# A change to a kernel

A Trainium2 kernel in raw Bass. Each change is traced through the code before it is run; then its result is given, and at the end why.

## The inputs

From the reference program:

~~~python
kernel_name = 'mk_xattn_seq_d2_seqx_r8_058e45'
~~~

The reference program's inputs, by name, type and shape:

~~~text
x: float32 [8, 256, 128]
ctx_1024: float32 [8, 512, 128]
mask_BxS2_bf1: bool [8, 512]
L0_xattn_swq: float32 [128, 128]
L0_xattn_sbq: float32 [128]
L0_xattn_swk: float32 [128, 128]
L0_xattn_sbk: float32 [128]
L0_xattn_swv: float32 [128, 128]
L0_xattn_sbv: float32 [128]
L0_xattn_swo: float32 [128, 128]
L0_xattn_sbo: float32 [128]
L0_xattn_cwq: float32 [128, 128]
L0_xattn_cbq: float32 [128]
L0_xattn_cwk: float32 [128, 128]
L0_xattn_cbk: float32 [128]
L0_xattn_cwv: float32 [128, 128]
L0_xattn_cbv: float32 [128]
L0_xattn_cwo: float32 [128, 128]
L0_xattn_cbo: float32 [128]
L0_xattn_w1: float32 [128, 512]
L0_xattn_b1: float32 [512]
L0_xattn_w2: float32 [512, 128]
L0_xattn_b2: float32 [128]
L0_xattn_g1: float32 [128]
L0_xattn_be1: float32 [128]
L0_xattn_g2: float32 [128]
L0_xattn_be2: float32 [128]
L0_xattn_g3: float32 [128]
L0_xattn_be3: float32 [128]
L1_xattn_Wq: float32 [128, 128]
L1_xattn_Wk: float32 [128, 128]
L1_xattn_Wv: float32 [128, 128]
L1_xattn_Wo: float32 [128, 128]
L1_xattn_g_q: float32 [128]
L1_xattn_g_c: float32 [128]
L1_xattn_g_out: float32 [128]
~~~

## The kernel

This version passes the check below. Parts that the changes do not touch are left out, as marked.

~~~python
from contextlib import ExitStack
import numpy as np
import concourse.bass as bass
from concourse import mybir
ALU = mybir.AluOpType
ACT = mybir.ActivationFunctionType
AX = mybir.AxisListType
F32 = mybir.dt.float32
BF16 = mybir.dt.bfloat16
U8 = mybir.dt.uint8
U32 = mybir.dt.uint32
B, LQ, LK, D, H, FF, WIN = 8, 256, 512, 128, 16, 512, 64
DH = D // H
P = 128
QT = LQ // P
CT_N = LK // P
BLK = WIN
NBLK = LQ // BLK
PAD = BLK
SCALE = float(DH) ** -0.5
NEG = -1.0e30
CAP = 1.0e20
TINY = 1.0e-30
LN_EPS, RMS_EPS = 1e-5, 1e-6
QUADS = H // 4
PAIRS = (3, 2, 1)
NG = sum(PAIRS)
HALF = P // 2
LOCAL = H // 2
ROW_X = DH * NG
ROW_0 = ROW_X + 3
ROW_M = HALF - 3
STACKS = 3
KEYS = (LQ, LK, LK)
TILES = (QUADS, H, H)
MAXT = (QT * QUADS, QT * H, QT * H)
UNITS = 3 * B
class Unit:
    def __init__(self, index):
        self.index = index
        self.stage, self.batch = divmod(index, B)
        self.parity, self.stack = index % 2, index % STACKS
def unit(index):
    return Unit(index) if 0 <= index < UNITS else None
ACT_SMALL = ("XC", "Q", "K", "V", "A", "T", "H")
DVE_SMALL = ("B", "M0", "M1", "D", "O", "F")
FIRST_STEP = "XC Q K"
SECOND_STEP = "XC Q B K X X V M0 X X"
SELF = "S XC B3 S raw Q M1 K X D P0 X A S P1 X M0 O S X V P2"
LAST_SELF = ("X S XC X B3 X S raw Q X M1 D X P0 X K X S A X X P1 X S X M0 X O X X V X P2 X")
CROSS_FFN = ("X S XC X S B3 X S raw Q X S K M1 X H P0a X S D X P0b F X S X S A P1a X S sq0 O X S P1b X S V sq1 X S "
             "M0 P2a X S T sq2 X S P2b X S S P3a S")
CROSS = ("X S XC X S B3 X S raw Q X S K M1 X S P0a X S D X S P0b X S A P1a X S O X S P1b X S V sq0 X S M0 P2a "
         "X S sq1 X S P2b X S T sq2 X S P3a")
LAST_STEP = "B3 raw D A O"
ALL = (0, 1, 2, 3)
SQUARES_OF = {"sq0": (0, 1), "sq1": (2, 3), "sq2": (4, 5)}
class Step:
    def __init__(self, i):
        self.i = i
        self.main, self.nxt, self.n, self.ahead = unit(i), unit(i + 1), unit(i + 2), unit(i + 3)
        self.far = unit(i + 4)
        self.before, self.old = unit(i - 1), unit(i - 2)
        self.ffn, self.ffn_old = (u if u is not None and u.stage == 1 else None for u in (unit(i - 2), unit(i - 3)))
        self.items = [item for item in self.all_items() if item[1] is not None]
    def order(self):
        if self.i < 0:
            return FIRST_STEP if self.i == -2 else SECOND_STEP
        if self.main is None:
            return LAST_STEP
        if self.main.stage == 0:
            return SELF if self.nxt.stage == 0 else LAST_SELF
        return CROSS_FFN if self.ffn_old is not None else CROSS
    def unit_of(self, name):
        if name in ("XC", "Q", "K"):
            return self.n
        if name in ("V", "M0"):
            return self.nxt
        if name == "M1":
            return self.main
        if name in ("D", "A", "O"):
            return self.before
        if name == "B":
            return unit(0)
        return self.ffn if name == "T" else self.ffn_old
    def all_items(self):
        tile = pair = 0
        for name in self.order().split():
            if name == "S":
                yield "scores", self.main, tile
                tile += 1
            elif name == "X":
                yield "maxima", self.nxt, pair
                pair += 1
            elif name == "raw":
                yield "raw", self.before, None
            elif name in SQUARES_OF:
                far = self.far
                yield "squares", far if far is not None and far.stage == 2 else None, SQUARES_OF[name]
            elif name == "B3":
                known = self.before is not None
                yield "values", self.before, (3, ALL if known and self.before.stage == 0 else (2, 3))
            elif name[0] == "P":
                yield "values", self.main, (int(name[1]), {"": ALL, "a": (0, 1), "b": (2, 3)}[name[2:]])
            else:
                yield "act" if name in ACT_SMALL else "dve", self.unit_of(name), name
STEPS = [Step(i) for i in range(-2, UNITS + 1)]
def ring_places():
    act, dve = {}, {}
    for s in STEPS:
        for kind, u, what in s.items:
            if kind == "scores":
                act["S", u.index, what] = len(act)
            elif kind == "maxima":
                dve["X", u.index, 2 * what] = len(dve)
                dve["X", u.index, 2 * what + 1] = len(dve)
            elif kind == "act":
                act[what, u.index] = len(act)
            elif kind == "dve":
                dve[what, u.index] = len(dve)
    return act, dve
ACT_AT, DVE_AT = ring_places()
ACT_RING, DVE_RING = 2, 3
def values_before(u, quad=0, chunk=0):
    done = sum(4 if i < B else 8 for i in range(u.index))
    return done + (quad if u.stage == 0 else 2 * quad + chunk // 2)
def values_after(u):
    return values_before(u) + (4 if u.stage == 0 else 8)
STACK_LOADS = 16 * 4
def mask_loads(u):
    return 32 * ((u.index - u.stack) // STACKS - (2 * B + (u.stack - 2 * B) % STACKS - u.stack) // STACKS + 1)
def two_layer_kernel(nc, a, out):
    with ExitStack() as ctx:
        def sb(name, shape, dt=F32):
            return ctx.enter_context(nc.sbuf_tensor(name, shape, dt))
        def sem(name):
            return ctx.enter_context(nc.semaphore(name))
        aps = ctx.enter_context(nc.psum_tensor("aps", [P, ACT_RING, 1024], F32))
        dps = ctx.enter_context(nc.psum_tensor("dps", [P, DVE_RING, 512], F32))
        pv = ctx.enter_context(nc.psum_tensor("pv", [P, 512], F32))
        kst = [sb(f"kst{i}", [P, LOCAL, LK], BF16) for i in range(STACKS)]
        qst = [sb(f"qst{i}", [P, LOCAL, LQ], BF16) for i in range(STACKS)]
        probs = sb("probs", [P, QUADS, 4 * 1024])
        vp = [sb(f"vp{i}", [P, 4, H, 32]) for i in range(2)]
        xs = sb("xs", [P, B, QT, D])
        xn = sb("xn", [P, QT, D])
        cin = [sb(f"cin{i}", [P, CT_N, D]) for i in range(2)]
        cn = sb("cn", [P, CT_N, D])
        xc = [sb(f"xc{i}", [P, PAD + LQ + LK]) for i in range(2)]
        qf, kf = sb("qf", [P, LQ]), sb("kf", [P, LK])
        qr, kr = sb("qr", [P, LQ]), sb("kr", [P, LK])
        qs, ks = sb("qs", [P, 3, LQ], BF16), sb("ks", [P, 3, LK], BF16)
        negmax = sb("negmax", [P, QT, H])
        mcap = [sb(f"mcap{i}", [P, QT, H // 2]) for i in range(2)]
        mrest = [sb(f"mrest{i}", [P, QT, H // 2]) for i in range(2)]
        msplit = [sb(f"msplit{i}", [P, QT, P], BF16) for i in range(2)]
        mT = [sb(f"mT{i}", [3 * H // 2, LQ], BF16) for i in range(2)]
        raw = sb("raw", [P, 512])
        den, rden = sb("den", [P, 4, 8]), sb("rden", [P, 4, 8])
        att = sb("att", [P, QT, D])
        attT = sb("attT", [P, LQ])
        xb = sb("xb", [P, QT, D])
        nsq, nsum, nms, nrs = sb("nsq", [P, D]), sb("nsum", [P, 6]), sb("nms", [P, 6]), sb("nrs", [P, 6])
        minushalf, spare = sb("minushalf", [P, 8]), sb("spare", [P, 8])
        x2, x2b = sb("x2", [P, QT, D]), [sb(f"x2b{i}", [P, QT, D]) for i in range(2)]
        x2T = sb("x2T", [P, LQ])
        hT = sb("hT", [P, FF // P, LQ])
        class Norm:
            def __init__(self, name):
                self.y, self.z, self.zg = (sb(name + end, [P, QT, D]) for end in ("_y", "_z", "_zg"))
                self.bst, self.bag = sb(name + "_bst", [P, QT, 6]), sb(name + "_bag", [P, QT, 2])
                self.sq, self.ysum = sb(name + "_sq", [P, D]), sb(name + "_ysum", [P, QT])
                self.ms, self.rs = sb(name + "_ms", [P, QT]), sb(name + "_rs", [P, QT])
                self.summed, self.stats = sem(name + "_summed"), sem(name + "_stats")
                self.root, self.normed, self.scaled = sem(name + "_root"), sem(name + "_normed"), sem(name + "_scaled")
        attn_norm, ffn_norm = Norm("attn"), Norm("ffn")
        ident = sb("ident", [P, P])
        identb = sb("identb", [P, P], BF16)
        band = sb("band", [P, P], BF16)
        pick = sb("pick", [P, 72])
        win = sb("win", [P, 9, P])
        w = {f"v{s}": win[:, 3 * s + 2, :] for s in range(2)}
        w["v2"] = sb("w2v", [P, P])[:, :]
        w.update({n + str(s): sb(f"w{s}{n}", [P, P])[:, :] for s in range(3) for n in "qk"})
        wo = sb("wo", [P, 3, D])
        w1, w2 = sb("w1", [P, FF]), sb("w2", [P, FF // P, D])
        cols = sb("cols", [P, 12])
        qk_cols = sb("qk_cols", [P, 4])
        bvb = sb("bvb", [P, 2, P])
        zero = sb("zero", [P, P])
        bo2 = [sb(f"bo2{s}", [P, D]) for s in range(2)]
        rows = sb("rows", [P, 10, D])
        bob = [rows[:, s, :] for s in range(2)]
        b2b = rows[:, 2, :]
        gam = [rows[:, 3 + i, :] for i in range(4)]
        bet = [rows[:, 7 + i, :] for i in range(3)]
        kmu = sb("kmu", [B, LK], U8)
        kmask = sb("kmask", [B, LK], BF16)
        qd = nc.dram_tensor("q_parts", [P, NG, LQ], BF16).ap()
        kd = nc.dram_tensor("k_parts", [P, NG, LK], BF16).ap()
        kmd = nc.dram_tensor("key_mask_rows", [B, LK], BF16).ap()
        qd_rows = qd.rearrange("(h d) g q -> (d g) h q", d=DH)
        kd_rows = kd.rearrange("(h d) g q -> (d g) h q", d=DH)
        x_first, first_loaded = sem("x_first"), sem("first_loaded")
        consts_loaded, x_loaded = sem("consts_loaded"), sem("x_loaded")
        stack_zeroed = [sem(f"stack_zeroed{i}") for i in range(STACKS)]
        stack_rows = [sem(f"stack_rows{i}") for i in range(STACKS)]
        mask_rows = [sem(f"mask_rows{i}") for i in range(STACKS)]
        zeros_loaded = [sem(f"zeros_loaded{i}") for i in range(STACKS)]
        mask_loaded, mask_made, mask_stored = sem("mask_loaded"), sem("mask_made"), sem("mask_stored")
# ... lines 211 to 214 left out
        ctx_loaded = [sem("ctx_loaded0"), sem("ctx_loaded1")]
        squares_summed, means_made, inputs_normed = sem("squares_summed"), sem("means_made"), sem("inputs_normed")
        act_filled, act_emptied = sem("act_filled"), sem("act_emptied")
        dve_filled, dve_emptied = sem("dve_filled"), sem("dve_emptied")
# ... lines 219 to 228 left out
        SQUARES = QT + CT_N
        def alone(eng):
            eng.sem_inc(waits_passed, 1)
        def rows_in(g, first, last):
            return slice(HALF * g + first, HALF * g + last)
        def halves(t):
            return t.rearrange("p t (g l) -> p t g l", g=2)
        def by_halves(weights):
            return weights.rearrange("p (a b e) -> p b a e", b=2, e=2 * DH)
        def as_halves(weights):
            return weights.rearrange("p (b a e) -> p b a e", b=2, a=QUADS)
        def ctx_loads(u):
            return 16 * ((u.index - B) // 2 + 1)
        def in_cross(u):
            return u.index - B
        def in_last(u):
            return u.index - 2 * B
        def load_rows(eng, i):
# ... lines 247 to 261 left out
        def first_loads():
            yield win[:, :, :], a["w_in"]
            yield cols[:, :], a["columns"]
            for g in range(2):
                yield (qk_cols[rows_in(g, 0, HALF), :],
                       a["columns"][:, 0:4].rearrange("(a b e) n -> a b e n", b=2, e=2 * DH)[:, g, :, :])
        def const_loads():
            yield identb[:, :], a["c_identb"]
            yield band[:, :], a["c_mask_q"][:, 1, :]
            yield wo[:, :, :], a["w_out"]
            yield pick[:, :], a["c_pick"]
            yield rows[:, :, :], a["vectors"].rearrange("(o v) d -> o v d", o=1).to_broadcast([P, 10, D])
            yield w1[:, :], a["L0_xattn_w1"]
            yield w2[:, :, :], a["L0_xattn_w2"].rearrange("(f p) d -> p f d", p=P)
        FIRST = 16 * len(list(first_loads()))
        CONSTS = 16 * len(list(const_loads()))
        STACK_ROWS = 16 * 10
        @block.sync
        def _(sp):
# ... lines 281 to 288 left out
            def load_context(u):
                if u.index >= B + 2:
                    if u.stage == 1 or u.index - 2 < 2 * B:
                        sp.wait_ge(act_filled, ACT_AT["XC", u.index - 2] + 1)
                    else:
                        sp.wait_ge(inputs_normed, in_last(u) - 1)
                sp.dma_start(cin[u.parity][:, :, :], a["ctx_1024"][u.batch].rearrange("(t p) d -> p t d", p=P)
                             ).then_inc(ctx_loaded[u.parity], 16)
            def store_q(n):
                if n.index > 0:
                    sp.wait_ge(stacks_loaded, STACK_LOADS * n.index)
                sp.wait_ge(q_steps, 3 * n.index + 3)
                at = 0
                for count in PAIRS:
                    sp.dma_start(qd[:, at:at + count, :], qs[:, 0:count, :]).then_inc(q_stored, 16)
                    at += count
            def store_k(n):
                nk = KEYS[n.stage]
                sp.wait_ge(k_steps, 3 * n.index + 3)
                at = 0
                for part, count in enumerate(PAIRS):
                    sp.dma_start(kd[:, at:at + count, 0:nk], ks[:, part:part + 1, 0:nk].to_broadcast([P, count, nk])
                                 ).then_inc(k_stored, 16)
                    at += count
            def load_mask(n):
                if n.index >= STACKS:
                    old = unit(n.index - STACKS)
                    sp.wait_ge(act_filled, ACT_AT["S", old.index, TILES[old.stage] - 1] + 1)
                for g in range(2):
                    extra = kst[n.stack][rows_in(g, ROW_X, ROW_0), :, :]
                    if n.stage == 1 and n.batch < STACKS:
                        sp.dma_start(extra, a["c_zeros"]).then_inc(zeros_loaded[n.stack], 16)
                    elif n.stage == 2:
                        src = kmd[n.batch].rearrange("(o p k) -> o p k", o=1, p=1)
                        sp.dma_start(extra[0:1, :, :], src.to_broadcast([1, LOCAL, LK])
                                     ).then_inc(mask_rows[n.stack], 16)
# ... lines 325 to 338 left out
            def store_out(u):
                sp.wait_ge(attn_norm.scaled, u.index + 1)
                sp.dma_start(out[u.batch].rearrange("(t p) d -> p t d", p=P), attn_norm.zg[:, :, :]
                             ).then_inc(out_stored, 16)
            def load_maxima(u, half):
                mine = slice(LOCAL // 2 * half, LOCAL // 2 * half + LOCAL // 2)
                sp.wait_ge(dve_emptied, DVE_AT[f"M{half}", u.index] + 1)
                for g in range(2):
                    sp.dma_start(qst[u.stack][rows_in(g, ROW_M, HALF), mine, :], mT[half][12 * g:12 * g + 12, :]
                                 ).then_inc(mrows_loaded[half], 16)
            for s in STEPS:
# ... lines 350 to 355 left out
                if s.i == 2:
                    sp.wait_ge(mask_made, 1)
                    sp.dma_start(kmd, kmask[:, :]).then_inc(mask_stored, 16)
                if s.main is not None:
                    load_maxima(s.main, 1)
                if s.far is not None and s.far.stage > 0:
                    load_context(s.far)
                if s.n is not None:
# ... lines 364 to 367 left out
                    store_k(s.n)
                early = s.main is None or s.main.stage > 0
                if s.n is not None and early:
                    load_stacks(s.n)
                if s.nxt is not None:
                    load_maxima(s.nxt, 0)
                if s.n is not None and not early:
                    load_stacks(s.n)
                if s.old is not None and s.old.stage == 2:
                    store_out(s.old)
            store_out(unit(UNITS - 1))
            sp.wait_ge(out_stored, 16 * B)
        @block.tensor
        def _(pe):
            pe.wait_ge(x_first, 32)
            def act_entry(*key):
                at = ACT_AT[key]
                if at >= ACT_RING:
                    pe.wait_ge(act_emptied, at - ACT_RING + 1)
                return aps[:, at % ACT_RING, :]
            def dve_entry(*key):
                at = DVE_AT[key]
                if at >= DVE_RING:
                    pe.wait_ge(dve_emptied, at - DVE_RING + 1)
                return dps[:, at % DVE_RING, :]
            def one_hot(g):
                return identb[rows_in(g, 0, HALF), HALF * g:HALF * g + BLK]
# ... lines 395 to 423 left out
            def max_scores(u, n):
                if n == 0:
# ... lines 426 to 428 left out
                    if u.index < STACKS:
                        pe.wait_ge(stack_rows[u.stack], STACK_ROWS)
                    if u.stage == 1 and u.batch < STACKS:
                        pe.wait_ge(zeros_loaded[u.stack], 32)
                tile, four = n // 2 % QT, n // 4
# ... lines 434 to 456 left out
                        mm = nc.tensor.matmul(dve_entry("X", u.index, n + g),
                                              q[rows_in(g, 0, ROW_M), four, tile * P:(tile + 1) * P],
                                              k[rows_in(g, 0, ROW_M), four, :], start=True, stop=True)
                        mm.then_inc(dve_filled, 1)
            def weighted_values(u, quad, chunks):
# ... lines 462 to 467 left out
                for c in chunks:
                    for j in range(4):
# ... lines 470 to 473 left out
                        dst = region * LQ + (c * BLK if u.stage == 0 else 0)
                        mm = nc.tensor.matmul(pv[32 * j:32 * j + 32, dst:dst + n], vp[u.parity][:, c, 4 * quad + j, :],
                                              probs[:, quad, src:src + n], start=(quad == 0 and c == 0),
                                              stop=(quad == QUADS - 1 and c == 3), skip_group_check=True)
                mm.then_inc(pv_done, 1)
            def act_small(name, u):
                dst = act_entry(name, u.index)
                s = u.stage
                x, ct = xc[u.parity][:, 0:PAD + LQ], xc[u.parity][:, PAD + LQ:]
                if name == "XC":
                    if s == 2:
                        pe.wait_ge(inputs_normed, in_last(u) + 1)
                    elif s == 1:
                        pe.wait_ge(x_ready, u.index - B + 1)
                        pe.wait_ge(ctx_loaded[u.parity], ctx_loads(u))
                    elif u.index == 2:
                        pe.wait_ge(x_loaded, 16)
                    for t in range(QT):
                        src = xn[:, t, :] if s == 2 else xs[:, u.batch, t, :]
                        mm = nc.tensor.transpose(dst[:, t * P:(t + 1) * P], src, ident[:, :])
                    if s > 0:
                        for t in range(CT_N):
                            src = cn[:, t, :] if s == 2 else cin[u.parity][:, t, :]
                            mm = nc.tensor.transpose(dst[:, LQ + t * P:LQ + (t + 1) * P], src, ident[:, :])
                elif name == "Q":
                    if u.index == 0:
                        pe.wait_ge(first_loaded, FIRST)
                        pe.wait_ge(qk_weights, 6)
                    pe.wait_ge(act_emptied, ACT_AT["XC", u.index] + 1)
                    mm = nc.tensor.matmul(dst[:, 0:LQ], w[f"q{s}"], x[:, PAD:], start=True, stop=True)
                elif name == "K":
                    pe.wait_ge(act_emptied, ACT_AT["XC", u.index] + 1)
                    mm = nc.tensor.matmul(dst[:, 0:KEYS[s]], w[f"k{s}"], x[:, PAD:] if s == 0 else ct,
                                          start=True, stop=True)
                elif name == "V":
                    if u.index == 0:
                        pe.wait_ge(pads_set, 2)
                        pe.wait_ge(v_weights, 1)
                    pe.wait_ge(act_emptied, ACT_AT["XC", u.index] + 1)
                    for c in range(4):
                        src = x[:, c * BLK:c * BLK + P] if s == 0 else ct[:, c * P:(c + 1) * P]
# ... lines 515 to 529 left out
            def dve_small(name, u):
# ... lines 531 to 538 left out
                elif name == "D":
                    pe.wait_ge(raw_copied, u.index + 1)
                    for t in range(QT):
                        for r in range(2):
                            at = (2 * t + r) * 72
                            mm = nc.tensor.matmul(dst[:, at:at + 72], raw[:, r * LQ + t * P:r * LQ + (t + 1) * P],
                                                  pick[:, :], start=True, stop=True)
                elif name == "O":
                    pe.wait_ge(act_emptied, ACT_AT["A", u.index] + 1)
                    for t in range(QT):
                        mm = nc.tensor.matmul(dst[:, t * D:(t + 1) * D], attT[:, t * P:(t + 1) * P], wo[:, s, :],
                                              start=True, stop=True)
                elif name in ("M0", "M1"):
                    half = int(name[1])
                    pe.wait_ge(m_steps[half], 5 * u.index + 5)
# ... lines 554 to 563 left out
            for s in STEPS:
                for kind, u, what in s.items:
# ... lines 566 to 569 left out
                    elif kind == "values":
                        weighted_values(u, *what)
                    elif kind == "act":
                        act_small(what, u)
                    elif kind == "dve":
                        dve_small(what, u)
        @block.scalar
        def _(act):
            act.wait_ge(power_set, 1)
            nc.scalar.copy(spare[:, :], minushalf[:, :])
            act.wait_ge(stack_zeroed[0], 2)
            load_rows(act, 0)
            act.wait_ge(first_loaded, FIRST)
            def entry(*key):
                act.wait_ge(act_filled, ACT_AT[key] + 1)
                return aps[:, ACT_AT[key] % ACT_RING, :]
            def exponentials(u, t):
                src = entry("S", u.index, t)
                quad, part = (t, 0) if u.stage == 0 else (t // 4, t % 4)
                if part % 2 == 0 and u.index > 0:
                    old = unit(u.index - 1)
                    act.wait_ge(pv_done, values_before(old, quad, 0 if old.stage == 0 else 2 if u.stage == 0 else part) + 1)
                nc.scalar.activation(probs[:, quad, part * 1024:(part + 1) * 1024], src, ACT.Exp, scale=SCALE
                                     ).then_inc(act_emptied, 1)
            def take(name, u):
                s = u.stage
                src = entry(name, u.index)
                if name == "XC":
                    n = LQ if s == 0 else LQ + LK
                    nc.scalar.copy(xc[u.parity][:, PAD:PAD + n], src[:, 0:n]).then_inc(act_emptied, 1)
                elif name in ("Q", "K"):
                    n = LQ if name == "Q" else KEYS[s]
                    dst, parts, steps, stored = (qf, qs, q_steps, q_stored) if name == "Q" else (kf, ks, k_steps, k_stored)
                    if u.index > 0:
                        act.wait_ge(steps, 3 * u.index)
                        act.wait_ge(stored, 48 * u.index)
                    for to in (dst[:, 0:n], parts[:, 0, 0:n]):
                        if s == 2:
                            ins = nc.scalar.copy(to, src[:, 0:n])
                        else:
                            col = 2 * s + (name == "K")
                            ins = nc.scalar.activation(to, src[:, 0:n], ACT.Identity, bias=qk_cols[:, col:col + 1])
                    ins.then_inc(act_emptied, 1)
                elif name == "V":
                    if u.index < 2:
                        act.wait_ge(values_set, 2)
                    else:
                        act.wait_ge(pv_done, values_after(unit(u.index - 2)))
                    for gg in range(2):
                        first = 4 * gg
                        ins = nc.scalar.copy(
                            vp[u.parity][:, :, :, :].rearrange("p c (r h) e -> p (c r) h e", r=2)
                            [:, :, first:first + 4, 16 * gg:16 * gg + DH],
                            src[:, 0:512].rearrange("p (c r h d) -> p (c r) h d", c=4, r=2, d=DH)
                            [:, :, first:first + 4, :])
                    ins.then_inc(act_emptied, 1)
                elif name == "A":
                    if u.index > 0:
                        act.wait_ge(dve_filled, DVE_AT["O", u.index - 1] + 1)
                    nc.scalar.copy(attT[:, :], src[:, 0:LQ]).then_inc(act_emptied, 1)
                elif name == "T":
                    nc.scalar.copy(x2T[:, :], src[:, 0:LQ]).then_inc(act_emptied, 1)
                elif name == "H":
                    if u.batch > 0:
                        act.wait_ge(dve_filled, DVE_AT["F", u.index - 1] + 1)
                    for f in range(FF // P):
                        ins = nc.scalar.activation(hT[:, f, :], src[:, f * LQ:(f + 1) * LQ], ACT.Gelu,
                                                   bias=cols[:, 6 + f:7 + f])
                    ins.then_inc(act_emptied, 1)
            def copy_raw(u):
                act.wait_ge(pv_done, values_after(u))
                if u.index > 0:
                    act.wait_ge(dve_filled, DVE_AT["D", u.index - 1] + 1)
                nc.scalar.copy(raw[:, :], pv[:, :]).then_inc(raw_copied, 1)
            def square_inputs(u, which):
                if which[0] == 0:
                    act.wait_ge(x_ready, u.index - B + 1)
                    act.wait_ge(ctx_loaded[u.parity], ctx_loads(u))
                    if u.batch > 0:
                        act.wait_ge(means_made, 2 * in_last(u))
                for k in which:
                    src = xs[:, u.batch, k, :] if k < QT else cin[u.parity][:, k - QT, :]
                    if in_last(u) * SQUARES + k > 0:
                        act.wait_ge(squares_summed, in_last(u) * SQUARES + k)
                    nc.scalar.activation(nsq[:, :], src, ACT.Square, accum_out=nsum[:, k:k + 1]
                                         ).then_inc(squares_summed, 1)
            for s in STEPS:
                for kind, u, what in s.items:
                    if kind == "scores":
                        exponentials(u, what)
                    elif kind == "act":
                        take(what, u)
                    elif kind == "raw":
                        copy_raw(u)
                    elif kind == "squares":
                        square_inputs(u, what)
        @block.vector
        def _(dve):
            nc.vector.memset(minushalf[:, :], -0.5).then_inc(power_set, 1)
            nc.vector.memset(zero[:, :], 0.0).then_inc(zero_set, 1)
            nc.vector.memset(kst[2][:, :, :].bitcast(U32), 0).then_inc(stack_zeroed[2], 1)
            nc.vector.memset(qst[2][:, :, :].bitcast(U32), 0).then_inc(stack_zeroed[2], 1)
            dve.wait_ge(first_loaded, FIRST)
            for s in range(3):
                for i, n in enumerate("qk"):
                    dst, src = as_halves(w[n + str(s)]), by_halves(win[:, 3 * s + i, :])
                    if s == 2:
                        ins = nc.vector.tensor_scalar(dst, src, cols[:, 4 + i:5 + i], None, ALU.mult)
                    else:
                        ins = nc.vector.tensor_copy(dst, src)
                    ins.then_inc(qk_weights, 1)
            nc.vector.tensor_scalar(w["v2"], win[:, 8, :], cols[:, 5:6], None, ALU.mult).then_inc(v_weights, 1)
            for i in range(2):
                nc.vector.memset(xc[i][:, 0:PAD], 0.0).then_inc(pads_set, 1)
            dve.wait_ge(zero_set, 1)
            for s in range(2):
                nc.vector.tensor_scalar(bvb[:, s, :], zero[:, :], cols[:, 10 + s:11 + s], None, ALU.add
                                        ).then_inc(bias_cols, 1)
            for i in range(2):
                nc.vector.memset(vp[i][:, :, :, :], 0.0).then_inc(zero_set, 1)
            for i in range(2):
                dve.wait_ge(zero_set, 2 + i)
                for gg in range(2):
                    for r in range(2):
                        heads = slice(4 * (2 * r + gg), 4 * (2 * r + gg) + 4)
                        ins = nc.vector.memset(vp[i][:, :, heads, 16 * gg + DH:16 * gg + 2 * DH], 1.0)
                ins.then_inc(values_set, 1)
            def make_key_mask():
                dve.wait_ge(mask_loaded, 16)
                nc.vector.tensor_scalar(kmask[:, :], kmu[:, :], -NEG, NEG, ALU.mult, ALU.add).then_inc(mask_made, 1)
            def entry(*key):
                dve.wait_ge(dve_filled, DVE_AT[key] + 1)
                return dps[:, DVE_AT[key] % DVE_RING, :]
# ... lines 703 to 716 left out
            def take(name, u):
                s = u.stage
                src = entry(name, u.index)
                if name == "B":
                    dve.wait_ge(consts_loaded, CONSTS)
                    nc.vector.tensor_tensor(bo2[0][:, :], src[:, 0:D], bob[0], ALU.add).then_inc(bias_made, 1)
                    nc.vector.tensor_tensor(bo2[1][:, :], src[:, D:2 * D], bob[1], ALU.add).then_inc(dve_emptied, 1)
                elif name == "D":
                    both = src[:, 0:4 * 72].rearrange("p (g c) -> p g c", g=4)
# ... lines 726 to 731 left out
                    nc.vector.tensor_tensor(
                        att[:, :, :].rearrange("p t (r h d) -> p (t r) h d", r=2, d=DH),
                        both[:, :, 0:64].rearrange("p g (h d) -> p g h d", d=DH),
                        rden[:, :, :].rearrange("p g (h o) -> p g h o", o=1).to_broadcast([P, 4, 8, DH]),
                        ALU.mult).then_inc(dve_emptied, 1)
                elif name in ("M0", "M1"):
                    half = int(name[1])
                    if u.index > 0:
                        dve.wait_ge(mrows_loaded[half], 32 * u.index)
                    nc.vector.tensor_copy(mT[half][:, :], src.bitcast(BF16)[0:3 * H // 2, 0:LQ]).then_inc(dve_emptied, 1)
                elif name in ("O", "F"):
                    chain, other = (attn_norm, xb) if name == "O" else (ffn_norm, x2b[u.parity])
                    count = u.index if name == "O" else in_cross(u)
                    if name == "O":
# ... lines 746 to 751 left out
                    nc.vector.tensor_tensor(chain.y[:, :, :].rearrange("p t d -> p (t d)"), src[:, 0:QT * D],
                                            other[:, :, :].rearrange("p t d -> p (t d)"), ALU.add
                                            ).then_inc(dve_emptied, 1)
                    dve.wait_ge(dve_emptied, DVE_AT[name, u.index] + 1)
                    for t in range(QT):
                        if s == 2:
                            nc.vector.tensor_tensor_reduce(chain.sq[:, :], chain.y[:, t, :], chain.y[:, t, :], 1.0, 0.0,
                                                           ALU.mult, ALU.add, chain.ysum[:, t:t + 1]
                                                           ).then_inc(chain.stats, 1)
                            if t < QT - 1:
                                dve.wait_ge(chain.stats, QT * count + t + 1)
                        else:
                            nc.vector.bn_stats(chain.bst[:, t, :], chain.y[:, t, :]).then_inc(chain.summed, 1)
                    if s < 2:
                        for t in range(QT):
                            dve.wait_ge(chain.summed, QT * count + t + 1)
                            alone(dve)
                            nc.vector.bn_aggr(chain.bag[:, t, :], chain.bst[:, t, :]).then_inc(chain.stats, 1)
            for s in STEPS:
                if s.i == 1:
                    make_key_mask()
                for kind, u, what in s.items:
                    if kind == "maxima":
                        maximum(u, 2 * what)
                        maximum(u, 2 * what + 1)
                    elif kind == "dve":
                        take(what, u)
        @block.gpsimd
        def _(pool):
            for i in range(2):
                nc.gpsimd.memset(kst[i][:, :, :].bitcast(U32), 0).then_inc(stack_zeroed[i], 1)
                nc.gpsimd.memset(qst[i][:, :, :].bitcast(U32), 0).then_inc(stack_zeroed[i], 1)
            for i in range(2):
                nc.gpsimd.memset(msplit[i][:, :, :], 0.0).then_inc(split_set, 1)
            pool.wait_ge(split_set, 2)
            pool.wait_ge(power_set, 1)
            def rows_of(t):
                return t.rearrange("p (o d) -> p o d", o=1).to_broadcast([P, QT, D])
            def split_maxima(u, half):
                steps, cap, rest = m_steps[half], halves(mcap[half][:, :, :]), halves(mrest[half][:, :, :])
                last = MAXT[u.stage] // 2 * (half + 1) - 1
                pool.wait_ge(dve_emptied, DVE_AT["X", u.index, last] + 1)
                if u.index > 0:
                    pool.wait_ge(dve_filled, DVE_AT[f"M{half}", u.index - 1] + 1)
                alone(pool)
                src = halves(negmax[:, :, H // 2 * half:H // 2 * (half + 1)])
                parts = msplit[half][:, :, 0:3 * H // 2].rearrange("p t (g i l) -> p t g i l", g=2, i=3)
                part = [parts[:, :, :, i, :] for i in range(3)]
                nc.gpsimd.tensor_scalar(cap, src, CAP, None, ALU.min).then_inc(steps, 1)
                nc.gpsimd.tensor_scalar(part[0], src, CAP, None, ALU.min).then_inc(steps, 1)
                pool.wait_ge(steps, 5 * u.index + 2)
                nc.gpsimd.tensor_tensor(rest, cap, part[0], ALU.subtract).then_inc(steps, 1)
                nc.gpsimd.tensor_tensor(part[1], cap, part[0], ALU.subtract).then_inc(steps, 1)
                pool.wait_ge(steps, 5 * u.index + 4)
                nc.gpsimd.tensor_tensor(part[2], rest, part[1], ALU.subtract).then_inc(steps, 1)
            def norm_inputs(u):
                pool.wait_ge(squares_summed, SQUARES * (in_last(u) + 1))
                alone(pool)
                nc.gpsimd.tensor_scalar(nms[:, :], nsum[:, :], 1.0 / D, RMS_EPS, ALU.mult, ALU.add
                                        ).then_inc(means_made, 1)
                pool.wait_ge(means_made, 2 * in_last(u) + 1)
                nc.gpsimd.tensor_tensor(nrs[:, :], nms[:, :], minushalf[:, 0:SQUARES], ALU.pow
                                        ).then_inc(means_made, 1)
                pool.wait_ge(means_made, 2 * in_last(u) + 2)
                pool.wait_ge(act_filled, ACT_AT["XC", u.index - 1] + 1)
                alone(pool)
                r = nrs[:, :].rearrange("p (t o) -> p t o", o=1).to_broadcast([P, SQUARES, D])
                nc.gpsimd.tensor_tensor(xn[:, :, :], xs[:, u.batch, :, :], r[:, 0:QT, :], ALU.mult)
                nc.gpsimd.tensor_tensor(cn[:, :, :], cin[u.parity][:, :, :], r[:, QT:, :], ALU.mult
                                        ).then_inc(inputs_normed, 1)
            def split(u, src, rest, parts, n, name, steps):
                pool.wait_ge(act_emptied, ACT_AT[name, u.index] + 1)
                nc.gpsimd.tensor_tensor(rest[:, 0:n], src[:, 0:n], parts[:, 0, 0:n], ALU.subtract).then_inc(steps, 1)
                nc.gpsimd.tensor_tensor(parts[:, 1, 0:n], src[:, 0:n], parts[:, 0, 0:n], ALU.subtract
                                        ).then_inc(steps, 1)
                pool.wait_ge(steps, 3 * u.index + 2)
                nc.gpsimd.tensor_tensor(parts[:, 2, 0:n], rest[:, 0:n], parts[:, 1, 0:n], ALU.subtract
                                        ).then_inc(steps, 1)
            def residual(u):
                if u.index > 0:
                    pool.wait_ge(dve_emptied, DVE_AT["O", u.index - 1] + 1)
                if u.index == 0:
                    pool.wait_ge(dve_emptied, DVE_AT["B", 0] + 1)
                    pool.wait_ge(bias_made, 1)
                    pool.wait_ge(x_loaded, 16)
                if u.stage > 0:
                    pool.wait_ge(x_ready, u.index - B + 1)
                alone(pool)
                if u.stage < 2:
                    ins = nc.gpsimd.tensor_tensor(xb[:, :, :], xs[:, u.batch, :, :], rows_of(bo2[u.stage][:, :]),
                                                  ALU.add)
                else:
                    ins = nc.gpsimd.tensor_copy(xb[:, :, :], xs[:, u.batch, :, :])
                ins.then_inc(xb_ready, 1)
            def root(chain, u, count):
                pool.wait_ge(chain.stats, QT * count + QT)
                alone(pool)
                if u.stage == 2:
                    nc.gpsimd.tensor_scalar(chain.ms[:, :], chain.ysum[:, :], 1.0 / D, RMS_EPS, ALU.mult, ALU.add
                                            ).then_inc(chain.root, 1)
                else:
                    src = chain.bag[:, :, 1:2].rearrange("p t o -> p (t o)")
                    nc.gpsimd.tensor_scalar(chain.ms[:, :], src, LN_EPS, None, ALU.add).then_inc(chain.root, 1)
                pool.wait_ge(chain.root, 2 * count + 1)
                nc.gpsimd.tensor_tensor(chain.rs[:, :], chain.ms[:, :], minushalf[:, 0:QT], ALU.pow
                                        ).then_inc(chain.root, 1)
                pool.wait_ge(chain.root, 2 * count + 2)
            def layer_norm(chain, u, count, g, dst, ready):
                root(chain, u, count)
                for t in range(QT):
                    nc.gpsimd.tensor_scalar(chain.z[:, t, :], chain.y[:, t, :], chain.bag[:, t, 0:1],
                                            chain.rs[:, t:t + 1], ALU.subtract, ALU.mult).then_inc(chain.normed, 1)
                pool.wait_ge(chain.normed, QT * count + QT)
                nc.gpsimd.tensor_tensor(chain.zg[:, :, :], chain.z[:, :, :], rows_of(gam[g]), ALU.mult
                                        ).then_inc(chain.scaled, 1)
                pool.wait_ge(chain.scaled, count + 1)
                nc.gpsimd.tensor_tensor(dst[:, :, :], chain.zg[:, :, :], rows_of(bet[g]), ALU.add
                                        ).then_inc(ready, 1)
            def finish_attention(u):
                chain = attn_norm
                if u.stage == 2:
                    if u.batch > 0:
                        pool.wait_ge(out_stored, 16 * u.batch)
                    root(chain, u, u.index)
                    for t in range(QT):
                        nc.gpsimd.tensor_scalar(chain.z[:, t, :], chain.y[:, t, :], chain.rs[:, t:t + 1], None,
                                                ALU.mult).then_inc(chain.normed, 1)
                    pool.wait_ge(chain.normed, QT * u.index + QT)
                    nc.gpsimd.tensor_tensor(chain.zg[:, :, :], chain.z[:, :, :], rows_of(gam[3]), ALU.mult
                                            ).then_inc(chain.scaled, 1)
                elif u.stage == 0:
                    layer_norm(chain, u, u.index, 0, xs[:, u.batch, :, :], x_ready)
                else:
                    if u.batch > 0:
                        pool.wait_ge(act_filled, ACT_AT["T", u.index - 1] + 1)
                    if u.batch > 1:
                        pool.wait_ge(dve_emptied, DVE_AT["F", u.index - 2] + 1)
                    layer_norm(chain, u, u.index, 1, x2, x2_steps)
                    pool.wait_ge(x2_steps, 2 * in_cross(u) + 1)
                    nc.gpsimd.tensor_tensor(x2b[u.parity][:, :, :], x2[:, :, :], rows_of(b2b), ALU.add).then_inc(x2_steps, 1)
            for s in STEPS:
                if s.main is not None:
                    split_maxima(s.main, 1)
                if s.before is not None:
                    residual(s.before)
                if s.n is not None:
                    split(s.n, qf, qr, qs, LQ, "Q", q_steps)
                    split(s.n, kf, kr, ks, KEYS[s.n.stage], "K", k_steps)
                late = s.main is not None and s.main.stage == 0
                if s.old is not None and not late:
                    finish_attention(s.old)
                if s.nxt is not None:
                    split_maxima(s.nxt, 0)
                if s.old is not None and late:
                    finish_attention(s.old)
                if s.ahead is not None and s.ahead.stage == 2:
                    norm_inputs(s.ahead)
                if s.ffn_old is not None:
                    layer_norm(ffn_norm, s.ffn_old, in_cross(s.ffn_old), 2, xs[:, s.ffn_old.batch, :, :], x_ready)
            finish_attention(unit(UNITS - 1))
def shape_constants():
    bf = np.dtype("bfloat16")
# ... lines 914 to 941 left out
def kernel(**inputs):
# ... lines 943 to 947 left out
    def take(*names):
        return [np.asarray(given.pop(n)) for n in names]
# ... lines 950 to 961 left out
    for name, value in given.items():
        value = np.ascontiguousarray(value)
        arrays[f"in_{name}_dram"] = value
        args[name] = nc.dram_tensor(f"in_{name}_dram", value.shape, _mybir.dt.from_np(value.dtype),
                                    kind="ExternalInput").ap()
    out = nc.dram_tensor("out_0_dram", (B, LQ, D), F32, kind="ExternalOutput").ap()
# ... lines 968 to 971 left out
~~~

## The check

Each version is built for the chip and then run in the instruction-level simulator with its race detector on. The run must end, and the outputs must be finite and agree with the reference within bounds. A version can fail by a data race, a semaphore race, a deadlock, NaN or inf, wrong values, a read of memory that it has not written, or a refusal by the build. The simulator fills memory that was never written with NaN and refuses most reads of bytes that still belong to an earlier tile. The race detector takes semaphore waits and drains, with what follows from them, as order. Queue order serves between TensorE's matmuls and transposes, except in the row-tile case below; on another engine it does not order a compute instruction's write after an earlier compute instruction's read, whatever the distance. It also counts as data races, when nothing orders them, two engines on one PSUM bank and 32-partition quadrant, reads included; two matmuls from different row tiles of one tiling mode into one bank and quadrant; and two Pool instructions in which different Q7 cores both read or both write the same 16 partitions, the cores being counted from each operand's start partition. A wait on an engine's compute instruction covers its earlier compute instructions. Most reads of SBUF or PSUM bytes last written under another tensor's name are refused, padding included.

## Change 1, to the kernel above

~~~diff
--- before.py
+++ after.py
@@ -46,12 +46,16 @@
 DVE_SMALL = ("B", "M0", "M1", "D", "O", "F")
 FIRST_STEP = "XC Q K"
 SECOND_STEP = "XC Q B K X X V M0 X X"
-SELF = "S XC B3 S raw Q M1 K X D P0 X A S P1 X M0 O S X V P2"
-LAST_SELF = ("X S XC X B3 X S raw Q X M1 D X P0 X K X S A X X P1 X S X M0 X O X X V X P2 X")
-CROSS_FFN = ("X S XC X S B3 X S raw Q X S K M1 X H P0a X S D X P0b F X S X S A P1a X S sq0 O X S P1b X S V sq1 X S "
-             "M0 P2a X S T sq2 X S P2b X S S P3a S")
-CROSS = ("X S XC X S B3 X S raw Q X S K M1 X S P0a X S D X S P0b X S A P1a X S O X S P1b X S V sq0 X S M0 P2a "
-         "X S sq1 X S P2b X S T sq2 X S P3a")
+SELF = "XC B3 Q raw K M1 S D S X P0 X V A P1 S M0 X S P2 X O"
+LAST_SELF = "XC S M1 K V B3 S X raw X Q X X X S P0 X P1 X P2 X S X X M0 X X D X X A X O X"
+CROSS_FFN = ("S X XC X S B3 S X Q X S raw sq0 M1 K X H X D X P0a A X P0b X S S F S X S P1a S X S P1b S X M0 S O "
+             "sq1 V X S sq2 P2a X T S P2b X S S X P3a")
+CROSS = ("XC S X B3 S X raw Q X K X S P0a X S M1 S D S X P0b S X S P1a X S S X P1b X sq0 V X A M0 S O S X S "
+         "P2a S X P2b X sq1 S S X T sq2 P3a X")
+NEXT_SELF = "XC B3 Q raw K M1 S D S X P0 X V A P1 S M0 X S P2 X O"
+FIRST_CROSS = ("XC S X B3 S X raw Q X K X S P0a X S M1 S D S X P0b S X S P1a X S S X P1b X sq0 V X A M0 S O S X S "
+               "P2a S X P2b X sq1 S S X T sq2 P3a X")
+LAST_CROSS = "S B3 S raw M1 S P0a S D S S P0b A S S P1a O S S P1b S S P2a S S P2b S S P3a"
 LAST_STEP = "B3 raw D A O"
 ALL = (0, 1, 2, 3)
 SQUARES_OF = {"sq0": (0, 1), "sq1": (2, 3), "sq2": (4, 5)}
@@ -69,7 +73,9 @@
         if self.main is None:
             return LAST_STEP
         if self.main.stage == 0:
-            return SELF if self.nxt.stage == 0 else LAST_SELF
+            return SELF if self.n.stage == 0 else NEXT_SELF if self.nxt.stage == 0 else LAST_SELF
+        if self.main.index in (B, UNITS - 1):
+            return FIRST_CROSS if self.main.index == B else LAST_CROSS
         return CROSS_FFN if self.ffn_old is not None else CROSS
     def unit_of(self, name):
         if name in ("XC", "Q", "K"):
~~~

### Trace

1. The diff, hunk by hunk.
 - Hunk 1 replaces `SELF`, `LAST_SELF`, `CROSS_FFN` and `CROSS`, and adds `NEXT_SELF` (same text as `SELF`), `FIRST_CROSS` (same text as `CROSS`) and `LAST_CROSS`. This reorders PE, ACT and DVE items. The `ACT_AT`/`DVE_AT` indices, and so the slots of `aps` (2) and `dps` (3), follow from it. The waits on `act_*`, `dve_*`, `pv_done`, `squares_summed` and `means_made` meet a new order.
 - Hunk 2, `order()`: main units 0–5 take `SELF`, 6 `NEXT_SELF`, 7 `LAST_SELF`, 8 `FIRST_CROSS`, 23 `LAST_CROSS`. The remaining steps take `CROSS_FFN` when `ffn_old` exists (i = 11..18), else `CROSS` (9, 10, 19..22).
 - The Pool and SP loops do not read these strings; they keep their order inside each step.

2. Does each string still carry all items?
 - `SELF`: S 4 times, X 4 times (8 maxima = `MAXT[0]`), P0, P1, P2, B3. M0 follows two X pairs, and `last = 8//2 - 1 = 3` needs two.
 - `LAST_SELF`: S 4 times. X before P0 is 5 pairs, 8 before the fourth S, 10 before M0 and 16 in all; M0 needs maxima up to 15, that is 8 pairs.
 - `LAST_CROSS`: S 16 times. P0a comes after three, P0b after six, P1a after eight, P1b after ten. P1b reads tiles 6 and 7. P2a after twelve, P2b after fourteen, P3a after sixteen. Its missing XC, Q, K, V, X and M0 belong to units above 23, which are None.
 The counts hold there.

3. `LAST_SELF` puts V before B3. ACT's V for unit 8 waits `pv_done >= values_after(unit(6))`, which PE's B3 supplies. Does PE reach B3? V itself needs a ring slot, and the entries before it are K and M1. ACT empties K before it stands at V. B3 needs only unit 6's exponentials, from the previous step. PE passes V and issues B3, so ACT is released. No cycle here, as far as the printed lines show.

4. K comes before Q in `LAST_SELF`, while Pool runs `split(s.n, qf, ... "Q")` first. ACT's K take waits `k_steps >= 27` and `k_stored >= 432` for unit 9. Those come from unit 8 in the previous step. Q is later emptied without needing K's split. Closed.

5. New XC positions: `SELF` at step 6 begins with XC(8), which waits `x_ready >= 1`. `finish_attention(unit(0))` runs on Pool in step 2, and needs only O(0) from step 1. `ctx_loaded[0]` for unit 8 comes from `load_context(s.far)` at i = 4. Closed.

6. M1 in the cross strings: it must precede the ninth S, because half 1's rows serve tiles 8..15 (the exact wait is left out in `scores`). `CROSS_FFN` has four S before M1, `CROSS` four. M1's own source, `split_maxima(s.main, 1)`, is Pool's first item of the step. Closed on the printed lines.

7. Squares. In `CROSS_FFN` the start is now `S X XC X S B3 S X Q X S raw sq0 M1 K X H ...`: sq0 stands before K. Previously sq0 followed K and nine X pairs. The question is what sq0 waits for.
 ACT's `square_inputs` says:
 `if u.batch > 0: act.wait_ge(means_made, 2 * in_last(u))`.
 The unit is `self.far = unit(i + 4)`, used only when its stage is 2.
 - i = 11: far = 15, stage 1, item dropped.
 - i = 12: far = 16, batch 0, no `means_made` wait. `x_ready >= 9` comes from the ffn norm of unit 8, Pool step 11. ACT passes.
 - i = 13: far = 17, batch 1, `in_last` = 1, so ACT waits `means_made >= 2`.

8. Who increments `means_made`? Only `norm_inputs`, twice per unit. The first call is for `s.ahead` with stage 2, that is i + 3 = 16, i = 13. So the count is 0 until Pool reaches `norm_inputs(unit(16))` in step 13.

9. Pool's program in step 13:
 - `split_maxima(unit(13), 1)`;
 - `residual(unit(12))`;
 - `split(unit(15), qf, ..., "Q", q_steps)`: waits `act_emptied >= ACT_AT["Q", 15] + 1`. Q is before sq0, so this passes;
 - `split(unit(15), kf, ..., "K", k_steps)`: waits `act_emptied >= ACT_AT["K", 15] + 1`;
 - only after these `finish_attention(unit(11))`, `split_maxima(unit(14), 0)` and `norm_inputs(unit(16))`.
 `act_emptied` for K(15) is incremented by ACT's `take("K", u)`, `ins.then_inc(act_emptied, 1)`. In ACT's stream this follows sq0 of the same step.
 Could the count reach `ACT_AT["K", 15] + 1` otherwise? Each act entry is emptied once, in ring order, by ACT itself; all later ones also lie behind sq0. Nothing else increments it in the printed take branches.

10. The cycle is then: ACT at sq0 waits for `means_made >= 2`; Pool gives it only after the K split; the K split waits for ACT's K take; that take is queued behind sq0. An engine's wait blocks its own later instructions, as each engine has a single instruction stream. The Trainium skill page "Trainium Architecture — The Big Picture" states that engines have their own streams and meet only through semaphores, so no other engine can step in. No timing breaks it.

11. Is the K split skipped in some way at i = 13? `s.n = unit(15)` exists, so it is not. Does PE matter? PE can issue M1 and K's matmul, then stops at a full `aps` ring. DVE stops for lack of filled entries, or goes on with X until PE stops. Neither adds to `means_made`.

12. `CROSS` at i = 19 has sq0 after K and after enough pairs: S X, S X, Q X, K X, P0a X, D S X, P0b X, P1a X and P1b X give at least eight. It would pass that wait, but step 13 comes first.

13. Could a race or bad value come before step 13? H(i-3) in `CROSS_FFN` precedes F and T; T(i-2) overwrites `x2T` only after its PE entry is filled, which follows H's reads. The `raw` copy waits for D of the previous unit, and every string places raw after B3. The waits in `weighted_values` on `raw_copied` and those in `maximum` on `negmax` are left out and are not guessed. The waits printed are keyed by `ACT_AT`/`DVE_AT` and move with the strings, so no earlier fault shows.

14. Weighing: the one fault found is certain on every schedule. ACT and Pool stop each other in step 13, before any stage 2 input is normalised. The forecast is that the run never ends, with ACT at `means_made >= 2` and Pool at `act_emptied` for K(15). An unseen race in the left-out lines is only a remote alternative.

Verdict before the run: it deadlocks (chance of passing: 2 in 100).

### Result

The version deadlocked.

~~~text
DeadlockException: Deadlock detected!
simulate(): machine quiescent with 10 timeline(s) still parked — deadlock:
  Core 0: ACT waits for PL, PL waits for ACT.
  Core 0: ACT is stuck at I-7916 (EventSemaphore, just before kernel.py:660): means_made (Sem141) is 0 and must be >= 2. PL I-11339 (TensorScalarPtr, kernel.py:816) would add 1, but comes 19 instructions after I-11307, where PL is stuck; 15 more instructions would add to it.
  Core 0: PL is stuck at I-11307 (TensorTensor, kernel.py:830): act_emptied (Sem144) is 194 and must be >= 195. ACT I-7924 (Activation, kernel.py:617) would add 1, but comes 5 instructions after I-7916, where ACT is stuck; 229 more instructions would add to it.
  Core 0: DVE is stuck at I-9673 (TensorReduce, kernel.py:721): dve_filled (Sem145) is 326 and must be >= 327. PE I-4431 (Matmult, kernel.py:463) would add 1, but comes 3 instructions after I-4427, where PE is stuck; 354 more instructions would add to it.
  Core 0: SP is stuck at I-445 (DMACopy, kernel.py:316): k_steps (Sem148) is 45 and must be >= 48. PL I-11307 (TensorTensor, kernel.py:830) would add 1, but PL is stuck at it; 26 more instructions would add to it.
  Core 0: PE is stuck at
~~~

## Trying a fix

Steps 7 to 10 of the trace found this: ACT at `sq0` needs `means_made` 2 and has 0; PL needs `act_emptied` 195 and has 194, for `K`. Besides `K`, `norm_inputs` stands behind `split_maxima(s.nxt, 0)`, hence eight X pairs. `sq0` must follow both, as `CROSS` already has it.

~~~diff
--- before.py
+++ after.py
@@ -49,5 +49,5 @@
 SELF = "XC B3 Q raw K M1 S D S X P0 X V A P1 S M0 X S P2 X O"
 LAST_SELF = "XC S M1 K V B3 S X raw X Q X X X S P0 X P1 X P2 X S X X M0 X X D X X A X O X"
-CROSS_FFN = ("S X XC X S B3 S X Q X S raw sq0 M1 K X H X D X P0a A X P0b X S S F S X S P1a S X S P1b S X M0 S O "
+CROSS_FFN = ("S X XC X S B3 S X Q X S raw M1 K X H X D X P0a A X P0b X sq0 S S F S X S P1a S X S P1b S X M0 S O "
              "sq1 V X S sq2 P2a X T S P2b X S S X P3a")
 CROSS = ("XC S X B3 S X raw Q X K X S P0a X S M1 S D S X P0b S X S P1a X S S X P1b X sq0 V X A M0 S O S X S "
~~~

Nine X pairs and `K` now precede `sq0`, while `split_maxima(s.nxt, 0)` needs maxima up to 15, the eighth pair. `finish_attention` needs only `O`, `T` and `F` of earlier steps, so Pool reaches `norm_inputs` and raises `means_made`. `sq0` stays before `sq1`, so the sums keep their order, and no PE or DVE item moves. The risk is a wait or race in left-out lines that the first deadlock hid; it looks modest. Chance of passing: 82 in 100.

The patched version passed the check.

The run confirms that nothing else in the new strings deadlocks or races in the check, left-out lines included, and that the outputs agree; the patched version was not run on a chip. The patch cures the fault: the wait on `means_made` stays, and the work that it needs now precedes it. It gives up the early `sq0` in `CROSS_FFN`, at i = 12 too, where `sq0` waits for no means. `CROSS` needs no mending.

## Why change 1 failed

Each engine stops at its own first unmet wait, so a wait must not stand ahead of work that its producer needs first. The rule comes from the code and the message; the Trainium skill gives engines separate streams joined by semaphores, so a chip would hang too (not run).

Before the change the waits were the same, but `sq0` followed `K` and ten X pairs, more than `split_maxima(s.nxt, 0)` needs.

The trace in hindsight. The forecast was right, by the real cause; steps 7 to 10 decided it. False details: step 3, "the entries before it are K and M1": `M1` is in the DVE ring; before V(8) in the ACT ring stand S(7,0) and K. Step 7, "nine X pairs": the old string has ten before `sq0`. Step 11, "M1 and K's matmul, then stops": H has index 195 and needs 194 emptied, which is met; `dve_filled` 326 shows that PE also filled D and three more pairs after K, likely stopping at A, index 196. Step 5, "`SELF` at step 6": that step takes `NEXT_SELF`, of the same text. Step 13, "The waits printed are keyed by `ACT_AT`/`DVE_AT`": not all are; those on `pv_done`, `squares_summed`, `x_ready` and `means_made` are not, and the last is the one that failed. Step 3 on B3, step 6 on `scores` and step 13 leaned on left-out lines. The failing run never reached the `CROSS` steps of step 12; the patched version ran them and passed, with `CROSS` and the other new strings except `CROSS_FFN` as the change wrote them.

To carry over. When instruction order strings are rewritten, list for each moved item the wait it makes on another engine, and check that engine's fixed program for an earlier wait on something now queued behind the moved item.
